# A change to a kernel

A Trainium2 kernel in raw Bass. Each change is traced through the code before it is run; then its result is given, and at the end why.

## The inputs

From the reference program:

~~~python
kernel_name = 'mk_macaron_d2_jaxref_r8_792da3'
~~~

The reference program's inputs, by name, type and shape:

~~~text
L0_attn_x: float32 [1, 2048, 128]
L0_attn_wq: float32 [128, 128]
L0_attn_wk: float32 [128, 128]
L0_attn_wv: float32 [128, 128]
L0_attn_wo: float32 [128, 128]
L0_attn_bo: float32 [128]
L0_ffn_Wr: float32 [8, 128]
L0_ffn_W1: float32 [8, 128, 512]
L0_ffn_b1: float32 [8, 512]
L0_ffn_Wo: float32 [512, 128]
L0_ffn_bo: float32 [128]
L0_ffn_gamma: float32 [128]
L0_ffn_beta: float32 [128]
L1_attn_W: float32 [384, 128]
L1_attn_b: float32 [384]
L1_ffn_W1: float32 [512, 128]
L1_ffn_b1: float32 [512]
L1_ffn_W2: float32 [128, 512]
L1_ffn_b2: float32 [128]
~~~

## The kernel

This version passes the check below. Parts that the changes do not touch are left out, as marked.

~~~python
from contextlib import ExitStack
import concourse.bass as bass
from concourse import mybir
F32 = mybir.dt.float32
BF16 = mybir.dt.bfloat16
F16 = mybir.dt.float16
I32 = mybir.dt.int32
ALU = mybir.AluOpType
ACT = mybir.ActivationFunctionType
AX = mybir.AxisListType
P = 128
T = 2048
D = 128
NB = T // P
CH = 512
NCH = T // CH
BPC = CH // P
H = 16
DH = D // H
G = 4
NG = H // G
SCALE = float(DH) ** -0.5
E = 8
HID = 512
HT = HID // P
# ... lines 26 to 34 stand in the diff
COLS = P // SLOT
MAX_ROW = TERMS * DH
MAX_PARTS = 2
MAX_UNIT = 16384.0
VW = 32
# ... lines 40 to 49 left out
    def wait(self):
        if self.count:
            self.engine.wait_ge(self.semaphore, self.count)
def macaron_layers(nc, x_in, wq, wk, wv, wo, bo, wr, w1, b1, wo2, bo2, gamma, beta,
# ... lines 54 to 57 left out
    def sb(name, shape, dt=F32):
        if name not in buffers:
            buffers[name] = stack.enter_context(nc.sbuf_tensor(name, shape, dt))
        return buffers[name]
    def sem(name):
        names[0] += 1
        return stack.enter_context(nc.semaphore(f"{name}_{names[0]}"))
    with stack:
        blk = stack.enter_context(nc.Block())
        psum = stack.enter_context(nc.psum_tensor("psum", [P, 8, CH], F32))
        x_res = sb("x_res", [P, NB, D])
        ident = sb("ident", [P, P])
        ident_bf = sb("ident_bf", [P, P], BF16)
        later_keys = sb("later_keys", [P, P], BF16)
        ones_mat = sb("ones_mat", [P, P])
        xn = sb("xn", [P, NB, D])
        xn_t = sb("xn_t", [P, T])
        hidden = sb("hidden", [P, 2, HT, CH])
        parts = sb("parts", [P, 8 * 2 * CH], F16)
        x_plus = sb("x_plus", [P, NB, D])
        q_slots = sb("q_slots", [P, NG, T], F16)
# ... lines 79 to 89 left out
        w1_parts = sb("w1_parts", [P, E, 2, HID], F16)
        w1_scale = sb("w1_scale", [P, 1])
        unscale = sb("unscale", [P, 1])
        b1_parts = sb("b1_parts", [P, HID], BF16)
        wo2_sb = sb("wo2_sb", [P, HT, D])
        bo2_bc = sb("bo2_bc", [P, D])
        gamma_half = sb("gamma_half", [P, D])
        beta_half = sb("beta_half", [P, D])
# ... lines 98 to 112 left out
        region_dram = nc.dram_tensor("expert_regions", [E * T, D], F32, kind="Internal").ap()
        sorted_dram = nc.dram_tensor("sorted_rows", [TILES * P, D], F32, kind="Internal").ap()
# ... lines 115 to 151 left out
        def norm_apply(dve, s, dst, src, b):
            return dve.tensor_scalar(dst[:, b, :], src[:, b, :], s.mean_var[:, b, 0:1], s.rstd[:, b:b + 1],
                                     ALU.subtract, ALU.mult)
        def bcast_blocks(tile2d, n):
            return tile2d[:, :].rearrange("p (a d) -> p a d", a=1).broadcast_to([P, n, D])
        class Norms:
            def __init__(self, name, order):
                self.ready, self.order = sem(name), order
                self.arrived = None
# ... lines 161 to 167 stand in the diff
                    own(dve.tensor_tensor(x_res[:, rows, :], x_plus[:, rows, :], x_res[:, rows, :], ALU.add))
                norm_stats(dve, own, scratch, x_res, chunk * BPC, BPC)
                norm_rstd(dve, own, scratch, 1e-5, chunk * BPC, BPC)
                for b in range(chunk * BPC, (chunk + 1) * BPC):
                    norm_apply(dve, scratch, xn, x_res, b).then_inc(self.ready, 1)
            PIECES = 6
            def make_piece(self, dve, own, scratch, chunk, piece):
# ... lines 175 to 186 left out
                else:
                    for b in range(b0 + 2 * (piece - 4), b0 + 2 * (piece - 3)):
                        norm_apply(dve, scratch, xn, x_res, b).then_inc(self.ready, 1)
        class Router:
# ... lines 191 to 193 left out
                self.top = sb("top", [P, BPC])
                self.tied = sb("tied", [P, BPC, E])
                self.onehot = sb("onehot", [P, NB, NPART, E], BF16)
                self.before = sb("before", [P, E], BF16)
                self.chunk_sum = sb("chunk_sum", [P, E])
                self.place_f = sb("place_f", [P, NB])
                self.place = sb("place", [P, NB], I32)
                self.onehot_ready, self.placed = sem("onehot_ready"), sem("placed")
            def turned_rows(self, n):
                return xn_t[:, (2 + n % 2) * CH:(3 + n % 2) * CH]
            def transposes(self, pe, bank, n):
                self.norms.wait(pe, self.order[n])
                for i in range(BPC):
                    last = pe.transpose(bank[:, i * P:(i + 1) * P], xn[:, self.order[n] * BPC + i, :], ident[:, :])
                return last
            def logits(self, pe, bank, n):
                for i in range(BPC):
                    last = pe.matmul(bank[:, i * E:(i + 1) * E], self.turned_rows(n)[:, i * P:(i + 1) * P], wr_t[:, :],
                                     start=True, stop=True)
                return last
            def ranks(self, pe, bank, n):
                pe.wait_ge(self.onehot_ready, n + 1)
                if n == 0:
                    pe.wait_ge(sorting_set, 9 + NPART)
                for i in range(BPC):
                    out_i = bank[:, i * E:(i + 1) * E]
                    pe.matmul(out_i, ones_bf[:, :], region_rows[:, :], start=True, stop=False)
                    if n:
                        pe.matmul(out_i, ones_bf[:, :], self.before[:, :], start=False, stop=False)
                    for j in range(i):
                        pe.matmul(out_i, ones_bf[:, :], self.onehot[:, n * BPC + j, 0, :], start=False, stop=False)
                    last = pe.matmul(out_i, earlier[:, :], self.onehot[:, n * BPC + i, 0, :], start=False, stop=True)
# ... lines 226 to 232 stand in the diff
                own.wait()
                own(dve.tensor_reduce(top[:, :], logit[:, :, :], axis=AX.X, op=ALU.max))
                own.wait()
                own(dve.tensor_tensor(tied[:, :, :], logit[:, :, :], per_block(top[:, :]), ALU.is_ge))
                own.wait()
                rank_b = rank[:, :].rearrange("p (a e) -> p a e", a=1).broadcast_to([P, BPC, E])
                own(dve.tensor_tensor(tied[:, :, :], tied[:, :, :], rank_b, ALU.mult))
# ... lines 240 to 247 stand in the diff
                return dve.tensor_tensor(self.tied[:, :, :], bank[:, 0:BPC * E].rearrange("p (b e) -> p b e", e=E),
                                         self.onehot[:, n * BPC:(n + 1) * BPC, 0, :], ALU.mult)
            def take_places(self, dve, own, n):
                blocks = slice(n * BPC, (n + 1) * BPC)
                own(dve.tensor_reduce(self.place_f[:, blocks], self.tied[:, :, :], axis=AX.X, op=ALU.add))
                own(dve.tensor_reduce(self.chunk_sum[:, :], self.onehot[:, blocks, 0, :].rearrange("p b e -> p e b"),
                                      axis=AX.X, op=ALU.add))
                own.wait()
                dve.tensor_copy(self.place[:, blocks], self.place_f[:, blocks]).then_inc(self.placed, 1)
                if n == 0:
                    own(dve.tensor_copy(self.before[:, :], self.chunk_sum[:, :]))
                else:
                    own(dve.tensor_tensor(self.before[:, :], self.before[:, :], self.chunk_sum[:, :], ALU.add))
                own.wait()
        class Projection:
            V_BANK = 3
            def __init__(self, w_qkv, biased, norms, order):
                self.w_qkv, self.biased, self.norms, self.order = w_qkv, biased, norms, order
                self.xnt_psum, self.xnt_ready = sem("xnt_psum"), sem("xnt_ready")
                self.proj_done, self.hi_ready, self.lo_ready = sem("proj_done"), sem("hi_ready"), sem("lo_ready")
# ... lines 268 to 277 left out
            def transposes(self, pe, n):
                self.norms.wait(pe, self.order[n])
                if n >= 2:
                    pe.wait_ge(self.xnt_ready, n)
                for i in range(BPC):
                    last = pe.transpose(self.t_bank(n)[:, i * P:(i + 1) * P], xn[:, self.order[n] * BPC + i, :], ident[:, :])
                last.then_inc(self.xnt_psum, 1)
# ... lines 285 to 299 left out
            def high_parts(self, act, n):
                act.wait_ge(self.xnt_psum, n + 1)
                act.copy(xn_t[:, n * CH:(n + 1) * CH], self.t_bank(n)).then_inc(self.xnt_ready, 1)
                for m in range(2):
                    act.wait_ge(self.proj_done, 2 * n + m + 1)
                    hi = self.parts_of(n, m)[:, 0, :]
# ... lines 306 to 332 left out
        def expert_layer(first, order, given, norms, next_norms, released=None, following=None):
            s1, s2 = NormScratch("norm"), NormScratch("norm_out")
            x_parts = parts[:, 0:4 * CH].rearrange("p (n r t) -> p n r t", n=2, r=2)
            logit = sb("logit", [P, BPC, E])
            top = sb("top", [P, BPC])
            tied = sb("tied", [P, BPC, E])
            onehot = sb("onehot", [P, NB, NPART, E], BF16)
            onehot_t = sb("onehot_t", [NPART * E, 2, CH], BF16)
# ... lines 341 to 345 left out
            xnt_psum, xhi_ready, xnt_ready = sem("xnt_psum"), sem("xhi_ready"), sem("xnt_ready")
            xlo_ready = sem("xlo_ready")
            logits_done, onehot_ready = sem("logits_done"), sem("onehot_ready")
            oht_psum, oht_ready = sem("oht_psum"), sem("oht_ready")
            mask_psum, mask_ready, xmask_ready = sem("mask_psum"), sem("mask_ready"), sem("xmask_ready")
            expert_mm, experts_done = sem("expert_mm"), sem("experts_done")
            gelu_done, down_done, y_ready = sem("gelu_done"), sem("down_done"), sem("y_ready")
# ... lines 353 to 434 left out
                def transposes(n):
                    norms.wait(pe, order[n])
                    if n >= 1:
                        pe.wait_ge(oht_ready, n)
                    for i in range(BPC):
                        last = pe.transpose(psum[:, PREP_BANK, i * P:(i + 1) * P], xn[:, order[n] * BPC + i, :], ident[:, :])
                    last.then_inc(xnt_psum, 1)
                def logits(n):
                    pe.wait_ge(xnt_ready, n + 1)
                    if first and n == 0:
                        pe.wait_ge(weights_on_dve, 2)
                    for i in range(BPC):
                        last = pe.matmul(psum[:, PREP_BANK, i * E:(i + 1) * E], xn_t[:, n * CH + i * P:n * CH + (i + 1) * P],
                                         wr_t[:, :], start=True, stop=True)
                    last.then_inc(logits_done, 1)
# ... lines 450 to 592 left out
                def gelus(n):
                    for t in range(HT):
                        act.wait_ge(experts_done, n * HT + t + 1)
                        if n >= 2:
                            act.wait_ge(down_done, n - 1)
                        act.activation(hidden[:, n % 2, t, :], psum[:, t, :], ACT.Gelu,
                                       scale=unscale[:, 0:1]).then_inc(gelu_done, 1)
# ... lines 600 to 662 left out
            def _(dve):
# ... lines 664 to 673 left out
                    def per_block(ap):
                        return ap.rearrange("p (b a) -> p b a", a=1).broadcast_to([P, BPC, E])
# ... lines 676 to 836 left out
                for k in range(NCH * E):
# ... lines 838 to 868 left out
                        other_weights_c()
                        qk_scales(0)
                    if first and n == 3 and e in (2, 4):
# ... lines 872 to 884 stand in the diff
            tiles_i = sb("tiles_i", [E, 2], I32)
            tiles_bf = sb("tiles_bf", [E, 1], BF16)
            first_tile = sb("first_tile", [E, 2])
            tile_shift = sb("tile_shift", [E, 1])
            shift_diag = sb("shift_diag", [E, E])
            from_first = sb("from_first", [E, TILES])
# ... lines 891 to 941 stand in the diff
                              for i in range(BPC)]
                    pe.wait_ge(lo_ready, n + 1)
                    for t in range(HT):
                        if n >= 1:
                            pe.wait_ge(gelu_done, HT * (n - 1) + t + 1)
                        pe.matmul(psum[:, t, :], b1_parts[:, t * P:(t + 1) * P],
                                  tile_experts[:, n * BPC:(n + 1) * BPC].rearrange("p (k a) -> p k a", a=1).broadcast_to(
                                      [P, BPC, P]), start=True, stop=False)
# ... lines 950 to 984 stand in the diff
                    act.wait_ge(sorted_psum, n + 1)
                    if n >= XBUFS:
# ... lines 987 to 1050 stand in the diff
                    own(dve.tensor_scalar(tiles_i[:, 1:2], tiles_i[:, 0:1], 7, None, ALU.arith_shift_right))
                    own.wait()
                    dve.tensor_copy(tiles_bf[:, :], tiles_i[:, 1:2]).then_inc(table_step, 1)
# ... lines 1054 to 1061 left out
                    dve.scalar_tensor_tensor(out=tile_choice[:, :], in0=tile_rank[0:E, :], scalar=first_tile[:, 1:2],
                                             in1=from_first[:, :], op0=ALU.is_lt, op1=ALU.mult).then_inc(table_step, 1)
                    dve.tensor_scalar(shift_diag[:, :], ident[0:E, 0:E], tile_shift[:, 0:1], float(-P), ALU.mult,
                                      ALU.mult).then_inc(table_step, 1)
                    dve.wait_ge(table_psum, 3)
                    own(dve.tensor_tensor(tile_f[:, :], shift_psum, tile_rank[0:1, :], ALU.add))
                    own.wait()
                    dve.tensor_scalar(tile_i[:, 1, :], tile_f[:, :], float(P), None, ALU.mult).then_inc(table_ready, 1)
                    own(dve.tensor_copy(tile_i[:, 0, :], expert_psum))
# ... lines 1071 to 1088 stand in the diff
                    dve.wait_ge(joined, n + 1)
                    dve.tensor_tensor(x_plus[:, lo:hi, :], psum[:, DOWN_BANK, :].rearrange("p (b d) -> p b d", d=D),
                                      x_plus[:, lo:hi, :], ALU.add).then_inc(y_ready, 1)
                    dve.wait_ge(y_ready, n + 1)
# ... lines 1093 to 1138 stand in the diff
            x_parts = parts[:, 0:4 * CH].rearrange("p (n r t) -> p n r t", n=2, r=2)
            up_done, relu_done, down_done = sem("up_done"), sem("relu_done"), sem("down_done")
            pool_pre, x_ready, stored = sem("pool_pre"), sem("x_ready"), sem("stored")
            @blk.tensor
            def _(pe):
                def features(n):
                    norms.wait(pe, order[n])
                    if n >= 2:
                        pe.wait_ge(lo_ready, n - 1)
                    for i in range(BPC):
                        last = pe.transpose(psum[:, 4 + n % 2, i * P:(i + 1) * P], xn[:, order[n] * BPC + i, :], ident[:, :])
                    last.then_inc(xnt_psum, 1)
                def down(n):
                    if n >= 2:
                        pe.wait_ge(x_ready, n - 1)
                    pe.wait_ge(relu_done, HT * (n + 1))
                    for i in range(BPC):
                        for t in range(HT):
                            last = pe.matmul(psum[:, 6 + n % 2, i * D:(i + 1) * D],
                                             hidden[:, n % 2, t, i * P:(i + 1) * P], tw2_t[:, t, :],
                                             start=(t == 0), stop=(t == HT - 1))
                    last.then_inc(down_done, 1)
                if released:
                    pe.wait_ge(*released)
                features(0)
                for n in range(NCH):
                    pe.wait_ge(lo_ready, n + 1)
                    for t in range(HT):
                        if n >= 1:
                            pe.wait_ge(relu_done, HT * (n - 1) + t + 1)
                        for xp in range(2):
                            last = pe.matmul(psum[:, t, :], tw1_t[:, t, :], x_parts[:, n % 2, xp, :],
                                             start=(xp == 0), stop=(xp == 1))
# ... lines 1172 to 1184 stand in the diff
                    act.wait_ge(xnt_psum, n + 1)
                    if n >= 2:
                        act.wait_ge(up_done, HT * (n - 1))
                    act.activation(x_parts[:, n % 2, 0, :], psum[:, 4 + n % 2, :], ACT.Copy,
                                   scale=X_SCALE).then_inc(hi_ready, 1)
                features(0)
                for n in range(NCH):
                    for t in range(HT):
                        act.wait_ge(up_done, n * HT + t + 1)
                        if n >= 2:
                            act.wait_ge(down_done, n - 1)
                        act.activation(hidden[:, n % 2, t, :], psum[:, t, :], ACT.Relu,
                                       bias=fb1_col[:, t:t + 1], scale=1.0 / X_SCALE).then_inc(relu_done, 1)
# ... lines 1198 to 1202 left out
            def _(pool):
                for n in range(NCH):
                    lo, hi = order[n] * BPC, (order[n] + 1) * BPC
                    norms.wait(pool, order[n])
# ... lines 1207 to 1209 left out
            def _(dve):
# ... lines 1211 to 1223 left out
                for n in range(NCH):
                    lo, hi = order[n] * BPC, (order[n] + 1) * BPC
# ... lines 1226 to 1238 left out
            def _(sp):
                if last_layer:
                    for n in range(NCH):
                        lo, hi = order[n] * BPC, (order[n] + 1) * BPC
# ... lines 1243 to 1296 left out
        def attention_layer(proj, layer, projected, given, next_norms, next_given, released, router=None):
# ... lines 1298 to 1321 left out
            S_BANKS, O_BANK, RING_BANKS, RING = 0, 4, 5, 3
# ... lines 1323 to 1528 left out
            def _(dve):
# ... lines 1530 to 1535 left out
                for turn, (items, (m_now, _, _, _)) in enumerate(zip(RING_ITEMS, PLAN)):
# ... lines 1537 to 1543 left out
                    for item in items:
# ... lines 1545 to 1548 left out
                        if kind == "scores":
                            s, i, kc, h0, heads = what
                            w = unit_width(s, i, kc)
                            dve.tensor_reduce(part_max[:, step_no[s] % 2, h0:h0 + heads, i, kc],
                                              psum[:, bank, 0:heads * w].rearrange("p (a k) -> p a k", a=heads),
                                              axis=AX.X, op=ALU.max).then_inc(ring_read, 1)
# ... lines 1555 to 1566 left out
                        elif kind == "project":
                            rows = x_res[:, what * BPC:(what + 1) * BPC, :]
# ... lines 1569 to 1584 left out
                        else:
                            (g, c), k = what, step_no[what]
                            rows = psum[:, bank, :].rearrange("p (b h w) -> p b h w", h=G, w=VW)
# ... lines 1588 to 1594 left out
                            if g == NG - 1 and not projected:
                                rows = slice(c * BPC, (c + 1) * BPC)
                                own(dve.tensor_tensor(x_res[:, rows, :], ctx[:, rows, :], x_res[:, rows, :], ALU.add))
                    for s in m_now:
# ... lines 1599 to 1602 left out
                        dve.tensor_reduce(neg_max[:, k % 2, :],
                                          part_max[:, k % 2, :, :, 0:s[1] + 1].rearrange("p h i c -> p (h i) c"),
                                          axis=AX.X, op=ALU.max, negate=True).then_inc(negmax_ready, 1)
# ... lines 1606 to 1614 left out
            def _(sp):
                def slots_of(n):
# ... lines 1617 to 1620 left out
                    for m in range(2):
                        sp.wait_ge(proj.lo_ready, 2 * n + m + 1)
# ... lines 1623 to 1625 left out
                    sp.wait_ge(parts_stored[n % 2], 16 * 2 * TERMS * (n // 2 + 1))
# ... lines 1627 to 1629 left out
                    if n == 0:
                        for h in range(G):
                            load_k_rows(sp, c, h).then_inc(q_landed[c], 16)
                for n in range(NCH - 1):
                    slots_of(n)
                for k, (g, c) in enumerate(STEPS):
                    if k == AHEAD:
                        slots_of(NCH - 1)
                    sp.wait_ge(ring_read, ring_no["max", STEPS[k]] + 1)
                    for r in range(MAX_PARTS):
                        sp.dma_start(q_slots[MAX_ROW + r::SLOT, g, c * CH:(c + 1) * CH],
                                     nm_parts[:, k % 2, r, :]).then_inc(negmax_landed[k % 4], 16)
                for i in range(4):
                    sp.wait_ge(negmax_landed[i], 16 * MAX_PARTS * len(STEPS[i::4]))
# ... lines 1644 to 1657 stand in the diff
        'L0_ffn_b1', 'L0_ffn_Wo', 'L0_ffn_bo', 'L0_ffn_gamma', 'L0_ffn_beta', 'L1_attn_W', 'L1_attn_b', 'L1_ffn_W1',
        'L1_ffn_b1', 'L1_ffn_W2', 'L1_ffn_b2']
_OUT_SHAPE = (1, T, D)
# ... lines 1661 to 1675 left out
~~~

## The check

Each version is built for the chip and then run in the instruction-level simulator with its race detector on. The run must end, and the outputs must be finite and agree with the reference within bounds. A version can fail by a data race, a semaphore race, a deadlock, NaN or inf, wrong values, a read of memory that it has not written, or a refusal by the build. The simulator fills memory that was never written with NaN and refuses most reads of bytes that still belong to an earlier tile.

## Change 1, to the kernel above

~~~diff
--- before.py
+++ after.py
@@ -26,9 +26,10 @@
 X_SCALE = 4096.0
 NEG = -1.0e30
 NPART = 3
-TILES = 24
+DENSE = 1
+TILES = 20
 TGROUPS = TILES // BPC
-assert TILES >= NB + E - 1
+assert TILES >= (NCH - DENSE) * BPC + E - 1
 TERMS = 3
 Q_PARTS, K_PARTS = (0, 1, 0), (0, 0, 1)
 SLOT = 32
@@ -161,7 +162,7 @@
             def wait(self, engine, chunk):
                 engine.wait_ge(self.ready, BPC * (self.order.index(chunk) + 1))
             def make(self, dve, own, scratch, chunk):
-                if self.arrived:
+                if self.arrived and chunk in self.arrived:
                     rows = slice(chunk * BPC, (chunk + 1) * BPC)
                     dve.wait_ge(self.arrived[chunk], 16 * BPC)
                     own.wait()
@@ -226,7 +227,7 @@
                 return last
             def take_logits(self, dve, bank):
                 return dve.tensor_copy(self.logit[:, :, :], bank[:, 0:BPC * E].rearrange("p (b e) -> p b e", e=E))
-            def choose(self, dve, own, n):
+            def choose(self, dve, own, n, copies=1):
                 def per_block(ap):
                     return ap.rearrange("p (b a) -> p b a", a=1).broadcast_to([P, BPC, E])
                 logit, top, tied = self.logit, self.top, self.tied
@@ -240,8 +241,9 @@
                 own.wait()
                 own(dve.tensor_reduce(top[:, :], tied[:, :, :], axis=AX.X, op=ALU.max))
                 own.wait()
-                own(dve.tensor_tensor(self.onehot[:, n * BPC:(n + 1) * BPC, 0, :], tied[:, :, :], per_block(top[:, :]),
-                                      ALU.is_equal))
+                for r in range(copies):
+                    own(dve.tensor_tensor(self.onehot[:, n * BPC:(n + 1) * BPC, r, :], tied[:, :, :],
+                                          per_block(top[:, :]), ALU.is_equal))
                 own.wait()
                 dve.sem_inc(self.onehot_ready, 1)
             def take_ranks(self, dve, bank, n):
@@ -872,13 +874,20 @@
                         qk_scales(e // 2)
                 finish(NCH - 1)
             return y_ready, NCH
-        def sorted_expert_layer(router, norms, next_norms, next_given, released):
+        def hybrid_expert_layer(router, norms, next_norms, next_given, released):
             s1, s2 = NormScratch("norm"), NormScratch("norm_out")
-            XBUFS = 3
+            XBUFS, AHEAD_E, NX = 3, 3, 4
             order, onehot, before, place_f, place = router.order, router.onehot, router.before, router.place_f, router.place
+            sorted_chunks, last = order[:NCH - DENSE], order[NCH - 1]
+            last_rows = slice(last * BPC, (last + 1) * BPC)
+            n_last = NCH - 1
             x_parts = parts[:, 0:2 * XBUFS * CH].rearrange("p (n r t) -> p n r t", n=XBUFS, r=2)
-            x_sorted = q_slots[:, :, :].rearrange("p g t -> p (g t)").bitcast(F32)[:, 0:TILES * D].rearrange(
-                "p (k d) -> p k d", d=D)
+            own_parts = parts[:, 6 * CH:8 * CH].rearrange("p (r t) -> p r t", r=2)
+            x_mask = parts[:, 8 * CH:16 * CH].rearrange("p (k r t) -> p k r t", k=NX, r=2)
+            slots = q_slots[:, :, :].rearrange("p g t -> p (g t)")
+            x_sorted = slots.bitcast(F32)[:, 0:TILES * D].rearrange("p (k d) -> p k d", d=D)
+            mask_sb = slots[:, 2 * TILES * D:2 * TILES * D + NX * CH].rearrange("p (k t) -> p k t", k=NX)
+            onehot_t = sb("onehot_t", [NPART * E, 2, CH], BF16)
             back_e = sb("back_e", [P, NB, E])
             back_f = sb("back_f", [P, NB])
             back = sb("back", [P, NB], I32)
@@ -891,51 +900,53 @@
             tile_choice = sb("tile_choice", [E, TILES])
             tile_f = sb("tile_f", [1, TILES])
             tile_i = sb("tile_i", [1, 2, TILES], I32)
-            T_BANKS, DOWN_BANK, LOGIT_BANK, RANK_BANK = 4, 6, 7, 6
-            xnt_psum, xnt_ready, logits_done = sem("xnt_psum"), sem("xnt_ready"), sem("logits_done")
-            ranked, counted = sem("ranked"), sem("counted")
+            T_BANKS, MASK_BANKS, DOWN_BANK, PREP_BANK = 4, 4, 6, 7
             table_psum, table_step, table_ready, back_ready = (
                 sem("table_psum"), sem("table_step"), sem("table_ready"), sem("back_ready"))
             scattered = sem("scattered")
             group_moved = [sem(f"group_moved{n}") for n in range(TGROUPS)]
             LANDED, STORED = 16 * BPC, 16 * BPC + 16
             sorted_psum, hi_ready, lo_ready = sem("sorted_psum"), sem("hi_ready"), sem("lo_ready")
+            last_on_pe, last_on_act = sem("last_on_pe"), sem("last_on_act")
+            TURNED_PE, LOGITS_PE, CHOICES_PE = 1, 2, 3
+            TURNED_ACT, CHOICES_ACT = 2, 3
+            mask_psum, mask_ready, xmask_ready, expert_mm = (
+                sem("mask_psum"), sem("mask_ready"), sem("xmask_ready"), sem("expert_mm"))
             experts_done, gelu_done, down_done = sem("experts_done"), sem("gelu_done"), sem("down_done")
             joined, y_ready, y_normed, y_scaled = sem("joined"), sem("y_ready"), sem("y_normed"), sem("y_scaled")
-            arrived = [sem(f"rows_arrived{c}") for c in range(NCH)]
+            arrived = {c: sem(f"rows_arrived{c}") for c in sorted_chunks}
             beta_added = sem("beta_added")
             next_norms.arrived = arrived
             def slots_of_group(n):
-                return (n % NCH) * BPC, (n % NCH + 1) * BPC
-            count_psum, first_psum, back_psum = psum[0:E, 0, 0:1], psum[0:E, 1, 0:1], psum[:, 7, 0:E]
+                c = last if n == TGROUPS else sorted_chunks[n % len(sorted_chunks)]
+                return c * BPC, (c + 1) * BPC
+            count_psum, first_psum, back_psum = psum[0:E, 0, 0:1], psum[0:E, 1, 0:1], psum[:, PREP_BANK, 0:E]
             expert_psum, shift_psum = psum[0:1, 2, 0:TILES], psum[0:1, 2, TILES:2 * TILES]
             choice_psum = psum[0:NPART * E, 2, 2 * TILES:3 * TILES]
             @blk.tensor
             def _(pe):
                 def tile_table():
-                    pe.wait_ge(counted, 1)
+                    pe.wait_ge(table_step, 1)
                     pe.matmul(count_psum, before[:, :], ones_bf[:, 0:1], start=True, stop=True).then_inc(table_psum, 1)
-                    pe.wait_ge(table_step, 1)
+                    pe.wait_ge(table_step, 2)
                     pe.matmul(first_psum, earlier[0:E, 0:E], tiles_bf[:, :], start=True,
                               stop=True).then_inc(table_psum, 1)
-                    pe.wait_ge(table_step, 2)
+                    pe.wait_ge(table_step, 3)
                     pe.matmul(expert_psum, expert_no[0:E, :], tile_choice[:, :], start=True, stop=True)
                     pe.matmul(shift_psum, tile_shift[:, :], tile_choice[:, :], start=True, stop=True)
                     pe.matmul(choice_psum, expert_rows[:, :], tile_choice[:, :], start=True,
                               stop=True).then_inc(table_psum, 1)
-                    pe.wait_ge(table_step, 3)
+                    pe.wait_ge(table_step, 4)
                     pe.matmul(back_psum, ones_mat[0:E, :], shift_diag[:, :], start=True, stop=True).then_inc(table_psum, 1)
                 def sorted_transposes(n):
                     pe.wait_ge(group_moved[n], LANDED)
-                    if n < 2:
-                        pe.wait_ge(xnt_ready, 1)
-                    else:
+                    if n >= 2:
                         pe.wait_ge(lo_ready, n - 1)
                     for i in range(BPC):
-                        last = pe.transpose(psum[:, T_BANKS + n % 2, i * P:(i + 1) * P], x_sorted[:, n * BPC + i, :],
-                                            ident[:, :])
-                    last.then_inc(sorted_psum, 1)
-                def experts(n):
+                        last_t = pe.transpose(psum[:, T_BANKS + n % 2, i * P:(i + 1) * P], x_sorted[:, n * BPC + i, :],
+                                              ident[:, :])
+                    last_t.then_inc(sorted_psum, 1)
+                def tiles(n):
                     if n == 0:
                         pe.wait_ge(table_ready, 2)
                     chosen = [pe.value_load(tile_i[0:1, 0, n * BPC + i:n * BPC + i + 1], min_val=0, max_val=E - 1)
@@ -950,35 +961,81 @@
                         for i in range(BPC):
                             for wp, xp in ((0, 0), (0, 1), (1, 0)):
                                 weights = w1_parts[:, bass.ds(chosen[i], 1), wp, t * P:(t + 1) * P]
-                                last = pe.matmul(psum[:, t, i * P:(i + 1) * P], weights.rearrange("p a i -> p (a i)"),
-                                                 x_parts[:, n % XBUFS, xp, i * P:(i + 1) * P], start=False,
-                                                 stop=(i, wp) == (BPC - 1, 1))
-                        last.then_inc(experts_done, 1)
+                                last_m = pe.matmul(psum[:, t, i * P:(i + 1) * P], weights.rearrange("p a i -> p (a i)"),
+                                                   x_parts[:, n % XBUFS, xp, i * P:(i + 1) * P], start=False,
+                                                   stop=(i, wp) == (BPC - 1, 1))
+                        last_m.then_inc(experts_done, 1)
+                def last_choices():
+                    pe.wait_ge(router.onehot_ready, NCH)
+                    bank = psum[0:NPART * E, PREP_BANK, 0:CH // 2].bitcast(BF16)
+                    for i in range(BPC):
+                        last_t = pe.transpose(bank[:, i * P:(i + 1) * P],
+                                              onehot[:, n_last * BPC + i, :, :].rearrange("p r e -> p (r e)"), ident_bf[:, :])
+                    last_t.then_inc(last_on_pe, 1)
+                def mask_of(e):
+                    if e >= 2:
+                        pe.wait_ge(mask_ready, e - 1)
+                    else:
+                        pe.wait_ge(lo_ready, TGROUPS)
+                    for i in range(BPC):
+                        last_m = pe.matmul(psum[:, MASK_BANKS + e % 2, i * P:(i + 1) * P],
+                                           onehot[:, n_last * BPC + i, 0, e:e + 1].broadcast_to([P, P]), ident_bf[:, :],
+                                           start=True, stop=True)
+                    last_m.then_inc(mask_psum, 1)
+                def masked_expert(e):
+                    pe.wait_ge(xmask_ready, e + 1)
+                    for t in range(HT):
+                        if e == 0:
+                            pe.wait_ge(gelu_done, HT * (TGROUPS - 1) + t + 1)
+                        for wp, xp in ((0, 0), (0, 1), (1, 0)):
+                            last_m = pe.matmul(psum[:, t, :], w1_parts[:, e, wp, t * P:(t + 1) * P],
+                                               x_mask[:, e % NX, xp, :], start=(e == 0 and (wp, xp) == (0, 0)),
+                                               stop=False)
+                    last_m.then_inc(expert_mm, 1)
+                def last_biases():
+                    pe.wait_ge(last_on_act, CHOICES_ACT)
+                    for t in range(HT):
+                        pe.matmul(psum[:, t, :], b1_parts[0:NPART * E, t * P:(t + 1) * P], onehot_t[:, 0, :],
+                                  start=False, stop=True).then_inc(experts_done, 1)
                 def down(n):
                     pe.wait_ge(gelu_done, HT * (n + 1))
                     if n >= 1:
                         pe.wait_ge(y_ready, n)
                     for i in range(BPC):
                         for t in range(HT):
-                            last = pe.matmul(psum[:, DOWN_BANK, i * D:(i + 1) * D],
-                                             hidden[:, n % 2, t, i * P:(i + 1) * P], wo2_sb[:, t, :],
-                                             start=(t == 0), stop=(t == HT - 1))
-                    last.then_inc(down_done, 1)
+                            last_m = pe.matmul(psum[:, DOWN_BANK, i * D:(i + 1) * D],
+                                               hidden[:, n % 2, t, i * P:(i + 1) * P], wo2_sb[:, t, :],
+                                               start=(t == 0), stop=(t == HT - 1))
+                    last_m.then_inc(down_done, 1)
                 pe.wait_ge(*released)
-                router.transposes(pe, psum[:, T_BANKS, :], NCH - 1).then_inc(xnt_psum, 1)
-                pe.wait_ge(xnt_ready, 1)
-                router.logits(pe, psum[:, LOGIT_BANK, :], NCH - 1).then_inc(logits_done, 1)
-                router.ranks(pe, psum[:, RANK_BANK, :], NCH - 1).then_inc(ranked, 1)
                 tile_table()
                 sorted_transposes(0)
-                sorted_transposes(1)
                 for n in range(TGROUPS):
-                    experts(n)
+                    tiles(n)
+                    if n == 0:
+                        sorted_transposes(1)
+                        pe.wait_ge(back_ready, 1)
+                        router.transposes(pe, psum[:, PREP_BANK, :], n_last).then_inc(last_on_pe, 1)
+                    if n == 1:
+                        pe.wait_ge(last_on_act, TURNED_ACT)
+                        router.logits(pe, psum[:, PREP_BANK, :], n_last).then_inc(last_on_pe, 1)
+                    if n == 2:
+                        last_choices()
                     if n + 2 < TGROUPS:
                         sorted_transposes(n + 2)
+                    if n == TGROUPS - 2:
+                        for e in range(AHEAD_E):
+                            mask_of(e)
                     if n >= 1:
                         down(n - 1)
-                down(TGROUPS - 1)
+                for e in range(E):
+                    if e + AHEAD_E < E:
+                        mask_of(e + AHEAD_E)
+                    masked_expert(e)
+                    if e == 2:
+                        down(TGROUPS - 1)
+                last_biases()
+                down(TGROUPS)
             @blk.scalar
             def _(act):
                 def high_part(n):
@@ -987,64 +1044,95 @@
                         act.wait_ge(experts_done, HT * (n - XBUFS + 1))
                     act.activation(x_parts[:, n % XBUFS, 0, :], psum[:, T_BANKS + n % 2, :], ACT.Copy,
                                    scale=X_SCALE).then_inc(hi_ready, 1)
-                act.wait_ge(xnt_psum, 1)
-                act.copy(router.turned_rows(NCH - 1), psum[:, T_BANKS, :]).then_inc(xnt_ready, 1)
-                high_part(0)
-                high_part(1)
-                for n in range(TGROUPS):
+                def last_turned():
+                    act.wait_ge(last_on_pe, TURNED_PE)
+                    act.activation(own_parts[:, 0, :], psum[:, PREP_BANK, :], ACT.Copy,
+                                   scale=X_SCALE).then_inc(last_on_act, 1)
+                    act.copy(router.turned_rows(n_last), psum[:, PREP_BANK, :]).then_inc(last_on_act, 1)
+                def last_choices():
+                    act.wait_ge(last_on_pe, CHOICES_PE)
+                    act.copy(onehot_t[:, 0, :], psum[0:NPART * E, PREP_BANK, 0:CH // 2].bitcast(BF16)).then_inc(last_on_act, 1)
+                def gelus(n):
                     for t in range(HT):
                         act.wait_ge(experts_done, n * HT + t + 1)
                         if n >= 2:
                             act.wait_ge(down_done, n - 1)
                         act.activation(hidden[:, n % 2, t, :], psum[:, t, :], ACT.Gelu,
                                        scale=unscale[:, 0:1]).then_inc(gelu_done, 1)
+                def mask_out(e):
+                    act.wait_ge(mask_psum, e + 1)
+                    if e >= NX:
+                        act.wait_ge(xmask_ready, e - NX + 1)
+                    act.copy(mask_sb[:, e % NX, :], psum[:, MASK_BANKS + e % 2, :]).then_inc(mask_ready, 1)
+                high_part(0)
+                for n in range(TGROUPS):
+                    gelus(n)
+                    if n == 0:
+                        high_part(1)
+                        last_turned()
+                    if n == 2:
+                        last_choices()
                     if n + 2 < TGROUPS:
                         high_part(n + 2)
+                    if n == TGROUPS - 2:
+                        for e in range(AHEAD_E):
+                            mask_out(e)
+                for e in range(AHEAD_E, E):
+                    mask_out(e)
+                gelus(TGROUPS)
             @blk.gpsimd
             def _(pool):
                 def join(n):
                     lo, hi = slots_of_group(n)
                     pool.wait_ge(group_moved[n], LANDED)
-                    if n >= NCH:
-                        pool.wait_ge(y_normed, n - NCH + 1)
+                    if n >= len(sorted_chunks):
+                        pool.wait_ge(y_normed, n - len(sorted_chunks) + 1)
                     pool.tensor_tensor(x_plus[:, lo:hi, :], x_sorted[:, n * BPC:(n + 1) * BPC, :], bcast_blocks(bo2_bc, BPC),
+                                       ALU.add).then_inc(joined, 1)
+                def join_last():
+                    pool.tensor_tensor(x_plus[:, last_rows, :], xn[:, last_rows, :], bcast_blocks(bo2_bc, BPC),
                                        ALU.add).then_inc(joined, 1)
                 def scale(n):
                     lo, hi = slots_of_group(n)
                     pool.wait_ge(y_normed, n + 1)
                     pool.tensor_tensor(xn[:, lo:hi, :], xn[:, lo:hi, :], bcast_blocks(gamma_half, BPC),
                                        ALU.mult).then_inc(y_scaled, 1)
-                for n in range(NCH):
-                    lo, hi = order[n] * BPC, (order[n] + 1) * BPC
-                    norms.wait(pool, order[n])
-                    pool.tensor_tensor(x_res[:, lo:hi, :], x_res[:, lo:hi, :], bcast_blocks(beta_half, BPC),
+                def add_beta(c):
+                    rows = slice(c * BPC, (c + 1) * BPC)
+                    norms.wait(pool, c)
+                    pool.tensor_tensor(x_res[:, rows, :], x_res[:, rows, :], bcast_blocks(beta_half, BPC),
                                        ALU.add).then_inc(beta_added, 1)
+                for n, c in enumerate(sorted_chunks):
                     pool.wait_ge(router.placed, n + 1)
                     for i in range(BPC):
                         b = n * BPC + i
                         pool.indirect_dma_start(out=region_dram, out_offset=bass.IndirectOffsetOnAxis(place[:, b:b + 1], 0),
-                                                in_=xn[:, lo + i, :], in_offset=None).then_inc(scattered, 16)
-                join(0)
-                join(1)
+                                                in_=xn[:, c * BPC + i, :], in_offset=None).then_inc(scattered, 16)
+                    add_beta(c)
+                add_beta(last)
+                for n in range(len(sorted_chunks)):
+                    join(n)
                 for n in range(TGROUPS):
                     scale(n)
-                    if n + 2 < TGROUPS:
-                        join(n + 2)
-                pool.wait_ge(back_ready, 1)
-                pool.wait_ge(beta_added, NCH)
+                    if n + len(sorted_chunks) < TGROUPS:
+                        join(n + len(sorted_chunks))
+                    elif n + len(sorted_chunks) == TGROUPS:
+                        join_last()
                 for n in range(TGROUPS):
                     pool.wait_ge(group_moved[n], STORED)
+                pool.wait_ge(back_ready, 2)
                 for c in next_norms.order:
-                    for i in range(BPC):
-                        b = order.index(c) * BPC + i
-                        pool.indirect_dma_start(out=x_plus[:, c * BPC + i, :], out_offset=None, in_=sorted_dram,
-                                                in_offset=bass.IndirectOffsetOnAxis(back[:, b:b + 1], 0)
-                                                ).then_inc(arrived[c], 16)
+                    if c in arrived:
+                        for i in range(BPC):
+                            b = order.index(c) * BPC + i
+                            pool.indirect_dma_start(out=x_plus[:, c * BPC + i, :], out_offset=None, in_=sorted_dram,
+                                                    in_offset=bass.IndirectOffsetOnAxis(back[:, b:b + 1], 0)
+                                                    ).then_inc(arrived[c], 16)
             @blk.vector
             def _(dve):
                 own = dve_chain.on(dve)
                 def tile_table():
-                    dve.sem_inc(counted, 1)
+                    dve.sem_inc(table_step, 1)
                     dve.wait_ge(table_psum, 1)
                     own(dve.tensor_scalar(tiles_i[:, 0:1], count_psum, float(P - 1), None, ALU.add))
                     own.wait()
@@ -1071,18 +1159,33 @@
                     own.wait()
                     dve.tensor_copy(tile_experts[0:NPART * E, :], choice_psum).then_inc(table_ready, 1)
                 def ways_back():
+                    blocks = (NCH - DENSE) * BPC
                     dve.wait_ge(table_psum, 4)
-                    own(dve.tensor_tensor(back_e[:, :, :], onehot[:, :, 0, :],
-                                          back_psum.rearrange("p (a e) -> p a e", a=1).broadcast_to([P, NB, E]), ALU.mult))
-                    own.wait()
-                    own(dve.tensor_reduce(back_f[:, :], back_e[:, :, :], axis=AX.X, op=ALU.add))
-                    own.wait()
-                    dve.tensor_tensor(back[:, :], back_f[:, :], place_f[:, :], ALU.add).then_inc(back_ready, 1)
+                    dve.tensor_tensor(back_e[:, 0:blocks, :], onehot[:, 0:blocks, 0, :],
+                                      back_psum.rearrange("p (a e) -> p a e", a=1).broadcast_to([P, blocks, E]),
+                                      ALU.mult).then_inc(back_ready, 1)
+                    dve.wait_ge(back_ready, 1)
+                    own(dve.tensor_reduce(back_f[:, 0:blocks], back_e[:, 0:blocks, :], axis=AX.X, op=ALU.add))
+                    own.wait()
+                    dve.tensor_tensor(back[:, 0:blocks], back_f[:, 0:blocks], place_f[:, 0:blocks],
+                                      ALU.add).then_inc(back_ready, 1)
                 def low_part(n):
                     dve.wait_ge(hi_ready, n + 1)
                     dve.scalar_tensor_tensor(out=x_parts[:, n % XBUFS, 1, :], in0=psum[:, T_BANKS + n % 2, :], scalar=X_SCALE,
                                              in1=x_parts[:, n % XBUFS, 0, :], op0=ALU.mult,
                                              op1=ALU.subtract).then_inc(lo_ready, 1)
+                def last_low_part():
+                    dve.wait_ge(last_on_act, TURNED_ACT)
+                    own(dve.scalar_tensor_tensor(out=own_parts[:, 1, :], in0=router.turned_rows(n_last), scalar=X_SCALE,
+                                                 in1=own_parts[:, 0, :], op0=ALU.mult, op1=ALU.subtract))
+                    own.wait()
+                def masked(e):
+                    dve.wait_ge(mask_ready, e + 1)
+                    if e >= NX:
+                        dve.wait_ge(expert_mm, e - NX + 1)
+                    dve.tensor_tensor(x_mask[:, e % NX, :, :], own_parts,
+                                      mask_sb[:, e % NX, :].rearrange("p (a t) -> p a t", a=1).broadcast_to([P, 2, CH]),
+                                      ALU.mult).then_inc(xmask_ready, 1)
                 def finish(n):
                     lo, hi = slots_of_group(n)
                     dve.wait_ge(down_done, n + 1)
@@ -1093,46 +1196,66 @@
                     norm_stats(dve, own, s2, x_plus, lo, BPC)
                     norm_rstd(dve, own, s2, 1e-12, lo, BPC)
                     if n == 0:
-                        dve.wait_ge(scattered, 16 * NB)
-                    if n >= NCH:
-                        dve.wait_ge(group_moved[n - NCH], STORED)
+                        dve.wait_ge(scattered, 16 * BPC * len(sorted_chunks))
+                    if len(sorted_chunks) <= n < TGROUPS:
+                        dve.wait_ge(group_moved[n - len(sorted_chunks)], STORED)
                     for b in range(lo, hi):
-                        last = norm_apply(dve, s2, xn, x_plus, b)
-                        if b < hi - 1:
-                            own(last)
-                    last.then_inc(y_normed, 1)
-                norms.make(dve, own, s1, order[NCH - 1])
-                dve.wait_ge(logits_done, 1)
-                own(router.take_logits(dve, psum[:, LOGIT_BANK, :]))
-                router.choose(dve, own, NCH - 1)
-                dve.wait_ge(ranked, 1)
-                own(router.take_ranks(dve, psum[:, RANK_BANK, :], NCH - 1))
-                own.wait()
-                router.take_places(dve, own, NCH - 1)
+                        apply = norm_apply(dve, s2, xn, x_plus, b)
+                        if b < hi - 1 or n == TGROUPS:
+                            own(apply)
+                    if n < TGROUPS:
+                        apply.then_inc(y_normed, 1)
+                    else:
+                        dve.wait_ge(beta_added, NCH)
+                        own.wait()
+                        own(dve.tensor_tensor(x_plus[:, lo:hi, :], xn[:, lo:hi, :], bcast_blocks(gamma_half, BPC), ALU.mult))
+                        own.wait()
+                        own(dve.tensor_tensor(x_res[:, lo:hi, :], x_plus[:, lo:hi, :], x_res[:, lo:hi, :], ALU.add))
                 tile_table()
                 ways_back()
+                norms.make(dve, own, s1, last)
                 low_part(0)
                 low_part(1)
-                for n in range(TGROUPS):
+                last_low_part()
+                for n in range(TGROUPS - 1):
                     if n + 2 < TGROUPS:
                         low_part(n + 2)
+                    if n == 0:
+                        dve.wait_ge(last_on_pe, LOGITS_PE)
+                        own(router.take_logits(dve, psum[:, PREP_BANK, :]))
+                        router.choose(dve, own, n_last, NPART)
+                    if n == TGROUPS - 2:
+                        for e in range(AHEAD_E):
+                            masked(e)
                     finish(n)
-                for c in next_norms.order[:next_given]:
+                for e in range(AHEAD_E, E - 1):
+                    masked(e)
+                finish(TGROUPS - 1)
+                masked(E - 1)
+                first_back = next_norms.order[0]
+                next_norms.make(dve, own, s1, first_back)
+                finish(TGROUPS)
+                for c in next_norms.order[1:next_given]:
                     next_norms.make(dve, own, s1, c)
             @blk.sync
             def _(sp):
+                def load(k, start):
+                    sp.dma_start(x_sorted[:, k, :], region_dram[bass.ds(start, P), :]).then_inc(group_moved[k // BPC], 16)
+                def start_of(k):
+                    return sp.value_load(tile_i[0:1, 1, k:k + 1], min_val=0, max_val=E * T - P)
                 sp.wait_ge(table_ready, 1)
-                for k in range(TILES):
-                    start = sp.value_load(tile_i[0:1, 1, k:k + 1], min_val=0, max_val=E * T - P)
-                    if k == 0:
-                        sp.wait_ge(scattered, 16 * NB)
-                    sp.dma_start(x_sorted[:, k, :], region_dram[bass.ds(start, P), :]).then_inc(group_moved[k // BPC], 16)
+                starts = [start_of(k) for k in range(BPC)]
+                sp.wait_ge(scattered, 16 * BPC * len(sorted_chunks))
+                for k, start in enumerate(starts):
+                    load(k, start)
+                for k in range(BPC, TILES):
+                    load(k, start_of(k))
                 for n in range(TGROUPS):
                     lo, hi = slots_of_group(n)
                     sp.wait_ge(y_scaled, n + 1)
                     sp.dma_start(sorted_dram[n * CH:(n + 1) * CH, :].rearrange("(k p) d -> p k d", p=P),
                                  xn[:, lo:hi, :]).then_inc(group_moved[n], 16)
-            return y_ready, TGROUPS
+            return y_ready, TGROUPS + 1
         def ternary_layer(last_layer, order, given, norms, next_norms, released, following=None):
             s1 = NormScratch("norm")
             xnt_psum, hi_ready, lo_ready = sem("xnt_psum"), sem("hi_ready"), sem("lo_ready")
@@ -1172,13 +1295,12 @@
                         last.then_inc(up_done, 1)
                     if n + 1 < NCH:
                         features(n + 1)
-                    elif following:
-                        following.transposes(pe, 0)
                     if n >= 1:
                         down(n - 1)
+                down(NCH - 1)
                 if following:
+                    following.transposes(pe, 0)
                     following.queries_keys(pe, 0)
-                down(NCH - 1)
             @blk.scalar
             def _(act):
                 def features(n):
@@ -1644,14 +1766,15 @@
             return ring_read, len(ring_no)
         UP, DOWN = (0, 1, 2, 3), (3, 2, 1, 0)
         TURNING = (0, 3, 1, 2)
-        orders = (UP, UP, DOWN, TURNING, TURNING, DOWN)
-        norms = [Norms(f"xn_ready{i}", order) for i, order in enumerate(orders)]
+        LATER = (3, 1, 0, 2)
+        orders = (UP, UP, DOWN, LATER, TURNING, DOWN)
+        norms = [Norms(f"xn_ready{i}", order) for i, order in enumerate((UP, UP, DOWN, LATER, LATER, DOWN))]
         projections = {1: Projection(w_qkv0, False, norms[1], orders[1]), 4: Projection(w_qkv1, True, norms[4], orders[4])}
         released = expert_layer(True, orders[0], 0, norms[0], norms[1], following=projections[1])
         router = Router(norms[2], orders[2])
         released = attention_layer(projections[1], 0, True, 3, norms[2], 3, released, router)
-        released = sorted_expert_layer(router, norms[2], norms[3], 1, released)
-        released = ternary_layer(False, orders[3], 1, norms[3], norms[4], released, projections[4])
+        released = hybrid_expert_layer(router, norms[2], norms[3], 2, released)
+        released = ternary_layer(False, orders[3], 2, norms[3], norms[4], released, projections[4])
         released = attention_layer(projections[4], 1, False, 3, norms[5], 3, released)
         ternary_layer(True, orders[5], 3, norms[5], None, released)
 _INS = ['L0_attn_x', 'L0_attn_wq', 'L0_attn_wk', 'L0_attn_wv', 'L0_attn_wo', 'L0_attn_bo', 'L0_ffn_Wr', 'L0_ffn_W1',
~~~

### Trace

1. Hunks in order.
   - Constants: `DENSE = 1`, `TILES = 20`, so TGROUPS is 5.
   - `Norms.make`: skips the arrival branch for a chunk not in `arrived`.
   - `choose`: gains `copies`.
   - Hybrid layer layout: `own_parts`, `x_mask`, `mask_sb`, `onehot_t`; mask banks 4 and 5, preparation bank 7.
   - PE, ACT, Pool, DVE, SP: chunks 3, 2, 1 are sorted; chunk 0 runs through eight masked experts.
   - Return value: `TGROUPS + 1`.
   - Ternary: `following.transposes` now comes after `down(NCH - 1)`.
   - Orders: LATER = (3,1,0,2); `next_given` is 2.

2. Capacity. Sorted rows number 12*128 = 1536, needing at most 12 + 7 = 19 tiles, and 20 exist. `sorted_dram` holds 2560 rows and five stores of CH = 512 fill it.

3. Buffer layout. `parts` has 16*CH columns: x_parts 0..6CH, own_parts 6CH..8CH, x_mask 8CH..16CH (4*2*CH). `q_slots` has 4*2048 = 8192 fp16: x_sorted takes 20*128*2 = 5120 and mask_sb 5120..7168. Nothing overlaps. Later attention refills of `q_slots` are partly unseen, but the masks are finite 0/1.

4. Table. Was the removed `counted` wait needed? `before` is last written in `take_places` for chunk index 2, whose final line is `own.wait()`; then `dve.sem_inc(table_step, 1)`. PE waits are 1, 2, 3, 4, matching sem_inc, tiles_bf, tile_choice and shift_diag. Lines 1054 to 1061 are left out.

5. Bank 7. Writers are back_psum, the turned rows, the logits and the choices. The second waits `back_ready, 1`, which is on the DVE read. Logits wait `last_on_act` 2, after both ACT reads. Choices wait `onehot_ready` 4 (three increments in attention, one here), after `take_logits`. ACT reads choices after `last_on_pe` 3. DVE forms the low part from `turned_rows`, so it does not read bank 7 beside ACT.

6. First trips for deadlock. PE: sorted_transposes(0), tiles(0), sorted_transposes(1), turned rows, sorted_transposes(2) (lo_ready 1). ACT: high_part(0), gelus(0), high_part(1), last_turned, high_part(2). DVE: make(last), low_part(0), low_part(1), last_low_part, low_part(2), then waits for the logits. PE reaches them after tiles(1), which needs lo_ready 2 and gelu_done 4. Both are there. `choose` precedes finish(0), so PE's wait for onehot_ready 4 at n = 2 is met.

7. Middle trip n = 3. mask_of(0) and mask_of(1) wait lo_ready 5, from low_part(4) at DVE n = 2, which comes before finish(2). mask_of(2) waits mask_ready 1; ACT gives it after gelus(3), which needs down_done 2 from down(1), already issued. Then down(2) needs y_ready 2. tiles(4) needs gelu_done up to 16, met by gelus(3). gelus(4) needs down_done 3, met by down(2).

8. Last trips. masked(6) needs expert_mm 3. PE gives it in e = 2, before down(4), which waits y_ready 4 from finish(3), earlier on DVE. mask_of(7) at e = 4 waits mask_ready 6; mask_out(5) waits xmask_ready 2. finish(4) waits down_done 5, then masked(7) waits expert_mm 4. last_biases raises experts_done 21..24 for gelus(5); down(5) waits y_ready 5. No cycle.

9. Mask reuse. mask_sb slot e%4 waits xmask_ready e-3; x_mask slot waits expert_mm e-3; bank 4+e%2 waits mask_ready e-1. These are the exact counts. The first two masks overwrite banks whose last readers are low_part(3) and low_part(4).

10. Accumulation. masked_expert(0) starts each bank t with start=True only at the first product, after gelu_done 16+t+1. Each bank holds one full-width group, and the Trainium skill's PSUM page says the first matmul clears the bank's bits; one start suffices. Later experts and the bias add. The bias reads 24 rows of onehot_t, filled from three copies by `choose(..., NPART)`; b1_parts rows 0..23 match its (r e) order.

11. Mask value. Stationary onehot[:, e] broadcast with moving identity gives out[m, n] = onehot[n, e], the same on every partition. Its columns match the turned rows of chunk 0.

12. Pool and groups. joined runs join0, 1, 2, then 3, 4, join_last: six in finish order. join_last reads xn rows of chunk 0, made before `add_beta(last)` passed its norm wait. finish(5) overwrites them only after joined 6. The store of group 0 reads xn chunk 3; finish(3) waits STORED 80. finish(0) waits scattered 192 = 16*4*3.

13. Removed `pool.wait_ge(beta_added, NCH)`: can make(3) read x_res before the beta add lands? It runs before finish(5), where DVE's beta_added wait stands. DVE has already waited joined 5 in finish(4), from a Pool instruction behind all four adds. The Trainium skill's GPSIMD page says each core starts the next instruction after finishing its own share, and an instruction completes only when all eight cores are done; so the join's increment implies the adds ended. This closes, provided the detector uses the same completion order.

14. Gather. Pool waits STORED for all groups and back_ready 2, then writes x_plus of 3, 1, 2. Their readers ended before y_normed 5, waited in scale(4). make(3) therefore needs nothing from finish(5): no cycle.

15. Chunk 0 later. make(0) skips its own.wait. Is the x_res write in finish(5) waited on? make(1) comes between and contains `own.wait()`, after finish(5). Closed. Ternary's remaining makes are partly in lines left out.

16. Orders. norms[4] counts by LATER and the projection reads by TURNING: chunk 3 waits 4, chunk 0 waits 12, chunk 1 waits 8, chunk 2 waits 16. All four are correct through `order.index`. The fourth chunk is 2 in both orders.

17. Ternary move. down(3) waits relu_done 16 and x_ready 2; neither visibly needs the following projection. ACT and DVE parts of that projection are left out. Moving it later removes no PE wait.

18. Weighing: no printed line yields a fault. The riskiest access is make(3)'s read of x_res after the Pool's beta add, closed by `dve.wait_ge(joined, n + 1)` in finish(4). The forecast is a pass, with residual doubt on unseen lines of the ternary layer and on the detector's handling of step 13.

Verdict before the run: it passes the check (chance of passing: 80 in 100).

### Result

The version passed the check.

## Why change 1 passed

A near version deadlocked:

~~~text
DeadlockException: Deadlock detected!
simulate(): machine quiescent with 17 timeline(s) still parked — deadlock:
  Core 0: DVE waits for PE, PE waits for DVE.
  Core 0: DVE is stuck at I-14929 (TensorScalarPtr, kernel.py:1354): down_done_121 (Sem220) is 2 and must be >= 3. PE I-14661 (Matmult, kernel.py:1280) would add 1, but comes 20 instructions after I-14640, where PE is stuck; 1 more instruction would add to it.
  Core 0: PE is stuck at I-14640 (Matmult, kernel.py:285): xn_ready4_8 (Sem107) is 8 and must be >= 12. DVE I-1
~~~

From that version to this one:

~~~diff
--- before.py
+++ after.py
@@ -1296,11 +1296,10 @@
                     if n + 1 < NCH:
                         features(n + 1)
-                    elif following:
-                        following.transposes(pe, 0)
                     if n >= 1:
                         down(n - 1)
+                down(NCH - 1)
                 if following:
+                    following.transposes(pe, 0)
                     following.queries_keys(pe, 0)
-                down(NCH - 1)
             @blk.scalar
             def _(act):
~~~

The riskiest place is the new order, at the point where the ternary layer hands over to the second projection. `following.transposes(pe, 0)` runs `self.norms.wait(pe, self.order[n])`. The projection's order starts with chunk 0 (`TURNING`), but `norms[4]` counts by `LATER = (3, 1, 0, 2)`. Chunk 0 is third there, so the wait is for 4*3 = 12.

The ternary layer also runs in `LATER`, so chunk 0 is its third chunk and needs `down(2)`. In the near version the transposes stood in the n = 3 trip, ahead of `down(n - 1)`, which is `down(2)`. PE waited for `xn_ready4_8` at 12 with 8 reached (chunks 3 and 1). DVE waited for `down_done_121` at 3 with 2 reached, and the add it needed, I-14661, came 20 instructions behind PE's stuck I-14640. The "1 more instruction" is likely `down(3)`.

This version issues `down(NCH - 1)` before `following.transposes(pe, 0)`, so both remaining increments are ahead of the wait. The message and the code's issue order on PE decide this. The DVE body of the layer is left out, so its side rests on the message.

Before the change both orders were `TURNING`. Chunk 0 was then first and needed only 4, which `down(0)` had already made reachable, so the early position was safe.

On a chip. No chip run of this version is shown, and a pass in the simulator leaves that open.

The trace in hindsight. The forecast was right. Step 16 correctly computed that chunk 0 waits 12, and step 17 correctly saw that the move removes no PE wait. Neither joined the two: 12 needs `down(2)`, so the move was required. The cross-engine tracing in steps 6 to 8 covered the hybrid layer only. Step 8 names expert_mm 3 for masked(6) and leaves out its mask_ready 7; PE issues that mask in e = 3 after down(4), whose waits are met, so no cycle follows. The pass settles, for the simulator, the doubt in step 13 about the detector's completion order. Steps 4, 15 and 17 rested partly on left-out lines.

To carry over. When a change reorders chunks, recompute every cumulative wait from the position of its chunk in the new order, and check that the instructions which let that count be reached are issued before the wait on the same in-order engine.
